# A change to a kernel

A Trainium2 kernel in Tile for eight cores. Each change is traced through the code before it is run; then its result is given, and at the end why.

## The reference

~~~python
import numpy as np
import jax
import jax.numpy as jnp
def _softmax(x, axis=-1):
    return jax.nn.softmax(x, axis=axis)
def _gelu(x):
    return jax.nn.gelu(x, approximate=True)
def _silu(x):
    return jax.nn.silu(x)
def _sigmoid(x):
    return jax.nn.sigmoid(x)
def _layernorm(x, axis=-1, eps=1e-05):
    m = jnp.mean(x, axis=axis, keepdims=True)
    v = jnp.var(x, axis=axis, keepdims=True)
    return (x - m) / jnp.sqrt(v + eps)
def _scatter_add(tgt, idx, src, axis=0):
    return tgt.at[idx].add(src)
def _segment_sum(src, seg, n):
    return jax.ops.segment_sum(src, seg, n)
kernel_name = 'mk_macaron_d1_jaxref_r4_95fe4b'
def setup_float32(seed: int=0):
    np.random.seed(seed)
    _w = jnp.asarray
    def _L0_attn_setup():
        import jax, jax.numpy as jnp
        import numpy as np
        import math
        D = 256
        H = 16
        DH = D // H
        def sinusoidal_pe(length, d):
            pos = jnp.arange(length, dtype=jnp.float32)[:, None]
            div = jnp.exp(jnp.arange(0, d, 2, dtype=jnp.float32) * (-math.log(10000.0) / d))
            ang = pos * div
            return jnp.stack([jnp.sin(ang), jnp.cos(ang)], axis=-1).reshape(length, d)
        def _relative_shift(pos_score):
            B, Hh, S1, S2 = pos_score.shape
            padded = jnp.concatenate([jnp.zeros((B, Hh, S1, 1), pos_score.dtype), pos_score], axis=-1)
            padded = padded.reshape(B, Hh, S2 + 1, S1)
            return padded[:, :, 1:].reshape(B, Hh, S1, S2)
        key = jax.random.key(0)
        ks = jax.random.split(key, 12)
        s = 0.02
        x = jax.random.normal(ks[0], (2, 512, D), dtype=jnp.float32)
        return {'x': x, 'ln_g': jnp.ones((D,), jnp.float32), 'ln_b': jnp.zeros((D,), jnp.float32), 'Wq': jax.random.normal(ks[1], (D, D), jnp.float32) * s, 'bq': jnp.zeros((D,), jnp.float32), 'Wk': jax.random.normal(ks[2], (D, D), jnp.float32) * s, 'bk': jnp.zeros((D,), jnp.float32), 'Wv': jax.random.normal(ks[3], (D, D), jnp.float32) * s, 'bv': jnp.zeros((D,), jnp.float32), 'Wp': jax.random.normal(ks[4], (D, D), jnp.float32) * s, 'Wo': jax.random.normal(ks[5], (D, D), jnp.float32) * s, 'bo': jnp.zeros((D,), jnp.float32), 'u_bias': jax.random.normal(ks[6], (H, DH), jnp.float32) * 0.05, 'v_bias': jax.random.normal(ks[7], (H, DH), jnp.float32) * 0.05}
    _L0_attn_in = _L0_attn_setup()
    def _L0_ffn_setup():
        import jax, jax.numpy as jnp
        import numpy as np
        D_MODEL = 256
        key = jax.random.key(0)
        k_x, k_w, k_a1, k_a2 = jax.random.split(key, 4)
        x = jax.random.normal(k_x, (4, 512, D_MODEL), dtype=jnp.float32)
        weight = jax.random.normal(k_w, (D_MODEL, D_MODEL), dtype=jnp.float32) * 0.02
        aux_weight1 = jax.random.normal(k_a1, (D_MODEL, D_MODEL), dtype=jnp.float32) * 0.02
        aux_weight2 = jax.random.normal(k_a2, (D_MODEL, D_MODEL), dtype=jnp.float32) * 0.02
        bias = jnp.zeros((D_MODEL,), dtype=jnp.float32)
        return {'x': x, 'weight': weight, 'aux_weight1': aux_weight1, 'aux_weight2': aux_weight2, 'bias': bias}
    _L0_ffn_in = _L0_ffn_setup()
    _d = {'L0_attn_x': _L0_attn_in['x'], 'L0_attn_ln_g': _L0_attn_in['ln_g'], 'L0_attn_ln_b': _L0_attn_in['ln_b'], 'L0_attn_Wq': _L0_attn_in['Wq'], 'L0_attn_bq': _L0_attn_in['bq'], 'L0_attn_Wk': _L0_attn_in['Wk'], 'L0_attn_bk': _L0_attn_in['bk'], 'L0_attn_Wv': _L0_attn_in['Wv'], 'L0_attn_bv': _L0_attn_in['bv'], 'L0_attn_Wp': _L0_attn_in['Wp'], 'L0_attn_Wo': _L0_attn_in['Wo'], 'L0_attn_bo': _L0_attn_in['bo'], 'L0_attn_u_bias': _L0_attn_in['u_bias'], 'L0_attn_v_bias': _L0_attn_in['v_bias'], 'L0_ffn_weight': _L0_ffn_in['weight'], 'L0_ffn_aux_weight1': _L0_ffn_in['aux_weight1'], 'L0_ffn_aux_weight2': _L0_ffn_in['aux_weight2'], 'L0_ffn_bias': _L0_ffn_in['bias']}
    _x0 = _d['L0_attn_x']
    _d['L0_attn_x'] = jax.random.normal(jax.random.fold_in(jax.random.key(0), 1), (8, 1024, 256), dtype=_x0.dtype)
    del _x0
    return _d
def reference_float32(L0_attn_x, L0_attn_ln_g, L0_attn_ln_b, L0_attn_Wq, L0_attn_bq, L0_attn_Wk, L0_attn_bk, L0_attn_Wv, L0_attn_bv, L0_attn_Wp, L0_attn_Wo, L0_attn_bo, L0_attn_u_bias, L0_attn_v_bias, L0_ffn_weight, L0_ffn_aux_weight1, L0_ffn_aux_weight2, L0_ffn_bias):
    def _L0_attn_ref(x, ln_g, ln_b, Wq, bq, Wk, bk, Wv, bv, Wp, Wo, bo, u_bias, v_bias):
        import jax, jax.numpy as jnp
        import numpy as np
        import math
        D = 256
        H = 16
        DH = D // H
        def sinusoidal_pe(length, d):
            pos = jnp.arange(length, dtype=jnp.float32)[:, None]
            div = jnp.exp(jnp.arange(0, d, 2, dtype=jnp.float32) * (-math.log(10000.0) / d))
            ang = pos * div
            return jnp.stack([jnp.sin(ang), jnp.cos(ang)], axis=-1).reshape(length, d)
        def _relative_shift(pos_score):
            B, Hh, S1, S2 = pos_score.shape
            padded = jnp.concatenate([jnp.zeros((B, Hh, S1, 1), pos_score.dtype), pos_score], axis=-1)
            padded = padded.reshape(B, Hh, S2 + 1, S1)
            return padded[:, :, 1:].reshape(B, Hh, S1, S2)
        B, S, Dm = x.shape
        dh = Dm // H
        scale = dh ** (-0.5)
        pe = sinusoidal_pe(S, Dm)
        mu = jnp.mean(x, axis=-1, keepdims=True)
        var = jnp.var(x, axis=-1, keepdims=True)
        xn = (x - mu) / jnp.sqrt(var + 1e-05) * ln_g + ln_b
        q = (xn @ Wq + bq).reshape(B, S, H, dh)
        k = (xn @ Wk + bk).reshape(B, S, H, dh)
        v = (xn @ Wv + bv).reshape(B, S, H, dh)
        p = (pe @ Wp).reshape(S, H, dh)
        content = jnp.einsum('bihd,bjhd->bhij', q + u_bias, k)
        pos = jnp.einsum('bihd,jhd->bhij', q + v_bias, p)
        pos = _relative_shift(pos)
        attn = jax.nn.softmax((content + pos) * scale, axis=-1)
        head = jnp.einsum('bhij,bjhd->bihd', attn, v).reshape(B, S, Dm)
        return head @ Wo + bo
    def _L0_ffn_ref(x, weight, aux_weight1, aux_weight2, bias):
        import jax, jax.numpy as jnp
        import numpy as np
        D_MODEL = 256
        h = jnp.einsum('btc,cd->btd', x, weight)
        h = jnp.einsum('btc,cd->btd', h, aux_weight1)
        h = jnp.einsum('btc,cd->btd', h, aux_weight2)
        return jnp.tanh(h + bias)
    x = L0_attn_x
    x = x + 0.5 * _L0_ffn_ref(_layernorm(x, axis=-1), L0_ffn_weight, L0_ffn_aux_weight1, L0_ffn_aux_weight2, L0_ffn_bias)
    x = x + _L0_attn_ref(_layernorm(x, axis=-1), L0_attn_ln_g, L0_attn_ln_b, L0_attn_Wq, L0_attn_bq, L0_attn_Wk, L0_attn_bk, L0_attn_Wv, L0_attn_bv, L0_attn_Wp, L0_attn_Wo, L0_attn_bo, L0_attn_u_bias, L0_attn_v_bias)
    x = x + 0.5 * _L0_ffn_ref(_layernorm(x, axis=-1), L0_ffn_weight, L0_ffn_aux_weight1, L0_ffn_aux_weight2, L0_ffn_bias)
    return x
_drawn_inputs = setup_float32
def setup_float32(seed=0):
    import zlib
    import numpy as np
    out = dict(_drawn_inputs(seed))
    spreads = {'L0_attn_ln_g': (1.0, 0.6),
     'L0_attn_ln_b': (0.0, 0.723),
     'L0_attn_bq': (0.0, 0.8),
     'L0_attn_bk': (0.0, 2.0),
     'L0_attn_bv': (0.0, 0.303),
     'L0_attn_bo': (0.0, 0.1),
     'L0_ffn_bias': (0.0, 0.1)}
    factors = {'L0_attn_Wq': 8.0,
     'L0_attn_Wk': 8.0,
     'L0_attn_Wv': 4.387,
     'L0_attn_Wp': 8.0,
     'L0_attn_u_bias': 8.0,
     'L0_attn_v_bias': 8.0}
    for name, (base, spread) in spreads.items():
        noise = np.random.default_rng([zlib.crc32(name.encode()), seed]).standard_normal(out[name].shape)
        drawn = base * np.exp(spread * noise) if base else spread * noise
        out[name] = jnp.asarray(drawn.astype(out[name].dtype))
    for name, factor in factors.items():
        out[name] = (out[name] * factor).astype(out[name].dtype)
    return out
def setup_inputs():
    return {k: jnp.asarray(v).astype(jnp.bfloat16) for k, v in setup_float32(0).items()}
def reference(**inputs):
    out = reference_float32(**{k: v.astype(jnp.float32) for k, v in inputs.items()})
    return jax.tree.map(lambda v: v.astype(jnp.bfloat16), out)
~~~

## The kernel

This version passes the check below.

~~~python
import math
import numpy as np
import concourse.bass as bass
from concourse import mybir
F32 = mybir.dt.float32
BF16 = mybir.dt.bfloat16
F16 = mybir.dt.float16
I32 = mybir.dt.int32
ALU = mybir.AluOpType
ACTF = mybir.ActivationFunctionType
AX = mybir.AxisListType
S = 1024
D = 256
H = 16
DH = 16
NF = 55
ROW_C = 2 * NF
ROW_SH = ROW_C + DH
NR = ROW_SH + 1
STAND_GAIN = 0.85
STAND_OFF = 31.0
EPS = 1e-5
def input_shard_spec():
    return {"L0_attn_x": (("core_a", "core_b", "hbm"), None, None)}
def _tables():
    w = np.exp(np.arange(0, D, 2) * (-math.log(10000.0) / D))
    m = np.arange(S)[:, None]
    pe = np.stack([np.sin(m * w), np.cos(m * w)], -1).reshape(S, D)
    nhi = 35
    nlo = NF - nhi
    lo = np.arange(nlo) / (nlo - 1) * w[nhi] * 1.05
    f = np.concatenate([w[:nhi], lo])
    def basis(t):
        t = np.asarray(t, np.float64)[:, None]
        return np.concatenate([np.cos(t * f), np.sin(t * f)], 1)
    B = basis(np.arange(S))
    u, s, vt = np.linalg.svd(B, full_matrices=False)
    X = vt.T @ ((s / (s**2 + 1e-6))[:, None] * (u.T @ pe))
    xt = np.zeros((D, 257))
    xt[:, : 2 * NF] = X.T
    xt[:, 128 : 128 + NF] = -X[NF:].T
    xt[:, 128 + NF : 128 + 2 * NF] = X[:NF].T
    xt[:, 256] = -(X.T @ basis([-1])[0])
    phi_l = np.zeros((128, S))
    phi_u = np.zeros((128, S))
    phi_l[: 2 * NF] = basis(np.arange(S) + S).T
    phi_u[: 2 * NF] = basis(np.arange(S)).T
    phi_l[ROW_SH] = phi_u[ROW_SH] = 1.0
    ctab = np.zeros((128, S))
    stab = np.zeros((128, S))
    r = (np.arange(S) + 1)[None, :] * f[:, None]
    ctab[: 2 * NF] = np.concatenate([np.cos(r), np.cos(r)])
    ctab[ROW_C:ROW_SH] = 1.0
    stab[: 2 * NF] = np.concatenate([np.sin(r), np.sin(r)])
    sela = np.zeros((128, 128))
    for hl in range(8):
        for d in range(DH):
            sela[hl * DH + d, ROW_C + d] = 1.0
    bmask = np.kron(np.eye(8), np.ones((DH, 1)))
    jj, ii = np.arange(128)[:, None], np.arange(128)[None, :]
    m1 = (ii == jj - 1).astype(np.float64)
    return dict(
        xt=xt.astype(np.float16), phi_l=phi_l.astype(np.float16), phi_u=phi_u.astype(np.float16),
        ctab=ctab.astype(np.float16), stab=stab.astype(np.float16), sela=sela.astype(np.float32),
        bmask=bmask.astype(np.float32), m1=m1.astype(np.float16),
        mu=(ii < jj).astype(np.uint16), ident=np.eye(128).astype(np.float16),
        row0=(jj == 0).astype(np.float32),
    )
def kernel(tc, ins, outs):
    nc = tc.nc
    out = outs[0]
    ins = {k: v[(slice(None),) * len(v.shape)] for k, v in ins.items()}
    T = _tables()
    dram = {k: nc.inline_tensor(v, name="cst_" + k)[:, :] for k, v in T.items()}
    with tc.sbuf_pool(name="const", bufs=1) as cp, \
         tc.sbuf_pool(name="work", bufs=2) as wp, \
         tc.sbuf_pool(name="ev", bufs=1) as ep, \
         tc.sbuf_pool(name="lp", bufs=3) as lp, \
         tc.sbuf_pool(name="pp", bufs=3) as pp, \
         tc.psum_pool(name="psc", bufs=2) as psc, \
         tc.psum_pool(name="psm", bufs=3) as psm, \
         tc.psum_pool(name="pacc", bufs=1) as pacc:
        def mtile(shape, dt=F32):
            return psm.tile(shape, dt, name="m", tag="m")
        x_sb = cp.tile([128, 8, D], BF16, name="x_sb")
        xv = ins["L0_attn_x"][0].rearrange("(t p) d -> p t d", p=128)
        for t in (4, 5, 6, 7, 0, 1, 2, 3):
            (nc.sync if t % 2 == 0 else nc.scalar).dma_start(out=x_sb[:, t, :], in_=xv[:, t, :])
        def wload(name, eng):
            w = cp.tile([128, 2, D], BF16, name="w_" + name)
            eng.dma_start(out=w[:], in_=ins[name].rearrange("(k p) n -> p k n", p=128))
            return w
        w0 = wload("L0_ffn_weight", nc.sync)
        w1 = wload("L0_ffn_aux_weight1", nc.scalar)
        w2 = wload("L0_ffn_aux_weight2", nc.sync)
        def cload(k, dt):
            a = T[k]
            tl = cp.tile(list(a.shape), dt, name="c_" + k)
            nc.gpsimd.dma_start(out=tl[:], in_=dram[k][:, :])
            return tl
        ident = cload("ident", F16)
        rows = cp.tile([1, 3, D], BF16, name="rows")
        for i, k in enumerate(("L0_ffn_bias", "L0_attn_bv", "L0_attn_bo")):
            nc.gpsimd.dma_start(out=rows[:, i, :], in_=ins[k].unsqueeze(0))
        vrow = cp.tile([12, 128], BF16, name="vrow")
        for i, k in enumerate(("L0_attn_ln_g", "L0_attn_ln_b", "L0_attn_bq", "L0_attn_bk")):
            nc.gpsimd.dma_start(out=vrow[2 * i : 2 * i + 2, :], in_=ins[k].rearrange("(k p) -> k p", p=128))
        nc.gpsimd.dma_start(out=vrow[8:10, :], in_=ins["L0_attn_v_bias"].rearrange("(k h) d -> k (h d)", k=2))
        nc.gpsimd.dma_start(out=vrow[10:12, :], in_=ins["L0_attn_u_bias"].rearrange("(k h) d -> k (h d)", k=2))
        uvr = cp.tile([16, 2, DH], BF16, name="uvr")
        nc.gpsimd.dma_start(out=uvr[:, 0, :], in_=ins["L0_attn_u_bias"][:, :])
        nc.gpsimd.dma_start(out=uvr[:, 1, :], in_=ins["L0_attn_v_bias"][:, :])
        wq = wload("L0_attn_Wq", nc.sync)
        wk = wload("L0_attn_Wk", nc.sync)
        wv = wload("L0_attn_Wv", nc.sync)
        wpp = wload("L0_attn_Wp", nc.sync)
        wo = wload("L0_attn_Wo", nc.sync)
        xt_sb = cp.tile([128, 2, 257], F16, name="xt_sb")
        nc.gpsimd.dma_start(out=xt_sb[:], in_=dram["xt"].rearrange("(k p) n -> p k n", p=128))
        bmask = cload("bmask", F32)
        sela = cload("sela", F32)
        ctab = cload("ctab", F16)
        stab = cload("stab", F16)
        m1 = cload("m1", F16)
        mu = cp.tile([128, 4, 128], mybir.dt.uint16, name="mu")
        for a in range(4):
            nc.gpsimd.dma_start(out=mu[:, a, :], in_=dram["mu"][:, :])
        row0 = cload("row0", F32)
        NK = 4
        KLU = [cp.tile([128, 2, S], F16, name=f"KLU{i}") for i in range(NK)]
        for i in range(NK):
            nc.sync.dma_start(out=KLU[i][:, 0, :], in_=dram["phi_l"][:, :])
            nc.sync.dma_start(out=KLU[i][:, 1, :], in_=dram["phi_u"][:, :])
        onesr = cp.tile([1, 128], BF16, name="onesr")
        nc.vector.memset(onesr[:], 1.0)
        identb = cp.tile([128, 128], BF16, name="identb")
        nc.vector.tensor_copy(out=identb[:], in_=ident[:])
        pt = mtile([128, 12], BF16)
        nc.tensor.transpose(pt[:], vrow[:], identb[0:12, 0:12])
        vcol = cp.tile([128, 12], F32, name="vcol")
        nc.vector.tensor_copy(out=vcol[:], in_=pt[:])
        G_, B_, BQ, BK, VB = (vcol[:, 2 * i : 2 * i + 2] for i in range(5))
        UB = vcol[:, 10:12]
        uvc = cp.tile([128, 2], F32, name="uvc")
        nc.vector.tensor_sub(out=uvc[:], in0=UB, in1=VB)
        bqv = cp.tile([128, 2], F32, name="bqv")
        nc.vector.tensor_add(out=bqv[:], in0=BQ, in1=VB)
        crf = cp.tile([16, DH], F32, name="crf")
        nc.vector.tensor_sub(out=crf[:], in0=uvr[:, 0, :], in1=uvr[:, 1, :])
        crr32 = cp.tile([16, 128], F32, name="crr32")
        nc.vector.memset(crr32[:], 0.0)
        nc.vector.tensor_copy(out=crr32[:, ROW_C : ROW_C + DH], in_=crf[:])
        ident32 = cp.tile([128, 128], F32, name="ident32")
        nc.vector.tensor_copy(out=ident32[:], in_=ident[:])
        pc = mtile([128, 16], F32)
        nc.tensor.transpose(pc[:], crr32[:], ident32[0:16, 0:16])
        crow = cp.tile([128, 16], F32, name="crow")
        nc.vector.tensor_copy(out=crow[:], in_=pc[:])
        w0T = cp.tile([128, 2, D], BF16, name="w0T")
        for a in range(2):
            pw = mtile([128, 2, 128], BF16)
            for k in range(2):
                nc.tensor.transpose(pw[:, k, :], w0[:, k, a * 128 : (a + 1) * 128], identb[:])
            nc.vector.tensor_copy(out=w0T[:, a, :], in_=pw[:].rearrange("p k n -> p (k n)"))
        def mm256(lhs, rhs, name):
            o = cp.tile([128, 2, D], BF16, name=name)
            for a in range(2):
                p = mtile([128, D])
                for k in range(2):
                    nc.tensor.matmul(p[:], lhsT=lhs[:, k, a * 128 : (a + 1) * 128], rhs=rhs[:, k, :], start=(k == 0), stop=(k == 1))
                nc.vector.tensor_copy(out=o[:, a, :], in_=p[:])
            return o
        w01T = mm256(w1, w0T, "w01T")
        wf = mm256(w01T, w2, "wf")
        GA = cp.tile([128, 2, 8, 128], F16, name="GA")
        GB = cp.tile([128, 2, 8, 128], F16, name="GB")
        wblk = cp.tile([128, 2, 8], F16, name="wblk")
        for kk in range(2):
            pg = mtile([128, 257])
            for k in range(2):
                nc.tensor.matmul(pg[:], lhsT=wpp[:, k, kk * 128 : (kk + 1) * 128], rhs=xt_sb[:, k, :], start=(k == 0), stop=(k == 1))
            ga = wp.tile([128, 128], F32, name="ga")
            gb = wp.tile([128, 129], F32, name="gb")
            nc.vector.tensor_add(out=ga[:], in0=pg[:, 0:128], in1=sela[:])
            nc.vector.tensor_copy(out=gb[:], in_=pg[:, 128:257])
            for hl in range(8):
                nc.gpsimd.tensor_scalar(out=GA[:, kk, hl, :], in0=ga[:], scalar1=bmask[:, hl : hl + 1], scalar2=None, op0=ALU.mult)
                nc.gpsimd.tensor_scalar(out=GB[:, kk, hl, :], in0=gb[:, 0:128], scalar1=bmask[:, hl : hl + 1], scalar2=None, op0=ALU.mult)
            nc.vector.tensor_scalar(out=wblk[:, kk, :], in0=bmask[:], scalar1=gb[:, 128:129], scalar2=None, op0=ALU.mult)
        def rsqrt(dst, var, n, a, b):
            v = wp.tile([128, n], F32, name=f"rv{n}")
            nc.vector.tensor_scalar(out=v[:], in0=var, scalar1=a, scalar2=b, op0=ALU.mult, op1=ALU.add)
            sh = wp.tile([128, n], I32, name=f"rs{n}")
            nc.vector.tensor_scalar(out=sh[:], in0=v[:].bitcast(I32), scalar1=1, scalar2=None, op0=ALU.logical_shift_right)
            y = wp.tile([128, n], F32, name=f"ry{n}")
            nc.vector.tensor_scalar(out=y[:].bitcast(I32), in0=sh[:], scalar1=-1.0, scalar2=float(0x5F3759DF), op0=ALU.mult, op1=ALU.add)
            tmp = wp.tile([128, n], F32, name=f"rt{n}")
            for it in range(3):
                nc.vector.tensor_mul(out=tmp[:], in0=y[:], in1=y[:])
                nc.vector.tensor_mul(out=tmp[:], in0=tmp[:], in1=v[:])
                nc.vector.tensor_scalar(out=tmp[:], in0=tmp[:], scalar1=-0.5, scalar2=1.5, op0=ALU.mult, op1=ALU.add)
                nc.vector.tensor_mul(out=(dst if it == 2 else y[:]), in0=y[:], in1=tmp[:])
        def stats(src, mv):
            st = wp.tile([128, 6], F32, name="bnst")
            nc.vector.bn_stats(out=st[:], in_=src)
            nc.vector.bn_aggr(out=mv, in_=st[:])
        def ffn(xhatT_src, p):
            for k in range(2):
                nc.tensor.matmul(p, lhsT=xhatT_src[:, k, :], rhs=wf[:, k, :], start=(k == 0), stop=False)
            nc.tensor.matmul(p, lhsT=onesr[:], rhs=rows[:, 0, :], start=False, stop=True)
        def transposed(src, idt, dt, name):
            p = mtile([128, 2, 128], dt)
            for k in range(2):
                nc.tensor.transpose(p[:, k, :], src[:, k * 128 : (k + 1) * 128], idt[:])
            o = wp.tile([128, 2, 128], dt, name=name)
            return p, o
        x1 = cp.tile([128, 8, D], F32, name="x1")
        xnT = cp.tile([128, 2, S + 1], F16, name="xnT")
        for half in (1, 0):
            ts = range(4 * half, 4 * half + 4)
            mv = wp.tile([128, 4, 2], F32, name="mv")
            rs = wp.tile([128, 4], F32, name="rs")
            for t in ts:
                stats(x_sb[:, t, :], mv[:, t % 4, :])
            rsqrt(rs[:], mv[:, :, 1], 4, 1.0, EPS)
            for t in ts:
                xh = wp.tile([128, D], BF16, name="xh")
                nc.vector.tensor_scalar(out=xh[:], in0=x_sb[:, t, :], scalar1=mv[:, t % 4, 0:1], scalar2=rs[:, t % 4 : t % 4 + 1], op0=ALU.subtract, op1=ALU.mult)
                p, xhT = transposed(xh, identb, BF16, "xhT")
                nc.scalar.copy(out=xhT[:], in_=p[:])
                ph = mtile([128, D])
                ffn(xhT, ph[:])
                th = wp.tile([128, D], F32, name="th")
                nc.scalar.activation(out=th[:], in_=ph[:], func=ACTF.Tanh)
                nc.vector.scalar_tensor_tensor(out=x1[:, t, :], in0=th[:], scalar=0.5, in1=x_sb[:, t, :], op0=ALU.mult, op1=ALU.add)
            mv2 = wp.tile([128, 4, 2], F32, name="mv2")
            rs2 = wp.tile([128, 4], F32, name="rs2")
            for t in ts:
                stats(x1[:, t, :], mv2[:, t % 4, :])
            rsqrt(rs2[:], mv2[:, :, 1], 4, 1.0 + EPS, EPS * EPS)
            for t in ts:
                xh = wp.tile([128, D], F16, name="xh2")
                nc.vector.tensor_scalar(out=xh[:], in0=x1[:, t, :], scalar1=mv2[:, t % 4, 0:1], scalar2=rs2[:, t % 4 : t % 4 + 1], op0=ALU.subtract, op1=ALU.mult)
                p = mtile([128, 2, 128], F16)
                for k in range(2):
                    nc.tensor.transpose(p[:, k, :], xh[:, k * 128 : (k + 1) * 128], ident[:])
                for k in range(2):
                    nc.scalar.activation(out=xnT[:, k, t * 128 : (t + 1) * 128], in_=p[:, k, :], func=ACTF.Identity, scale=G_[:, k : k + 1], bias=B_[:, k : k + 1])
        qvT = cp.tile([128, 2, S], F16, name="qvT")
        kT = cp.tile([128, 2, S], F16, name="kT")
        V = cp.tile([128, 8, H, DH + 1], BF16, name="V")
        nc.vector.memset(V[:].rearrange("p t h d -> p (t h d)"), 1.0)
        kmv = cp.tile([128, 2, 2], F32, name="kmv")
        krs = cp.tile([128, 2], F32, name="krs")
        kap = cp.tile([128, 2, H], F16, name="kap")
        nc.vector.memset(kap[:].rearrange("p a b -> p (a b)"), 0.0)
        mrow = cp.tile([H, S], F16, name="mrow")
        for half in (1, 0):
            sl = slice(half * 512, half * 512 + 512)
            pk = []
            for kk in range(2):
                p = mtile([128, 512])
                for k in range(2):
                    nc.tensor.matmul(p[:], lhsT=wk[:, k, kk * 128 : (kk + 1) * 128], rhs=xnT[:, k, sl], start=(k == 0), stop=(k == 1))
                if half == 1:
                    stats(p[:], kmv[:, kk, :])
                nc.vector.tensor_scalar(out=kT[:, kk, sl], in0=p[:], scalar1=kmv[:, kk, 0:1], scalar2=None, op0=ALU.subtract)
            if half == 1:
                rsqrt(krs[:], kmv[:, :, 1], 2, 1.0, 1e-12)
                nc.vector.tensor_mul(out=krs[:], in0=krs[:], in1=kmv[:, :, 1])
                for kk in range(2):
                    nc.vector.tensor_scalar(out=kap[:, kk, 8 * kk : 8 * kk + 8], in0=bmask[:], scalar1=krs[:, kk : kk + 1], scalar2=STAND_GAIN, op0=ALU.mult, op1=ALU.mult)
            pm = mtile([H, 512])
            for kk in range(2):
                p = mtile([128, 512])
                for k in range(2):
                    nc.tensor.matmul(p[:], lhsT=wq[:, k, kk * 128 : (kk + 1) * 128], rhs=xnT[:, k, sl], start=(k == 0), stop=(k == 1))
                nc.vector.tensor_scalar(out=qvT[:, kk, sl], in0=p[:], scalar1=bqv[:, kk : kk + 1], scalar2=None, op0=ALU.add)
                qa = wp.tile([128, 512], F16, name="qa")
                nc.scalar.activation(out=qa[:], in_=qvT[:, kk, sl], func=ACTF.Abs, bias=uvc[:, kk : kk + 1])
                nc.tensor.matmul(pm[:], lhsT=kap[:, kk, :], rhs=qa[:], start=(kk == 0), stop=(kk == 1))
            nc.vector.tensor_scalar(out=mrow[:, sl], in0=pm[:], scalar1=-1.0, scalar2=-4.0 * STAND_OFF, op0=ALU.mult, op1=ALU.add)
            for t in range(4 * half, 4 * half + 4):
                p = mtile([128, D])
                for k in range(2):
                    nc.tensor.matmul(p[:], lhsT=xnT[:, k, t * 128 : (t + 1) * 128], rhs=wv[:, k, :], start=(k == 0), stop=False)
                nc.tensor.matmul(p[:], lhsT=onesr[:], rhs=rows[:, 1, :], start=False, stop=True)
                nc.vector.tensor_copy(out=V[:, t, :, 0:DH], in_=p[:].rearrange("p (h d) -> p h d", h=H))
        pe_ = mtile([128, 8, H])
        for J in range(8):
            for kk in range(2):
                nc.tensor.matmul(pe_[:, J, kk * 8 : kk * 8 + 8], lhsT=qvT[:, kk, J * 128 : (J + 1) * 128], rhs=wblk[:, kk, :], start=(J == 0 and kk == 0), stop=True, skip_group_check=True)
        ne = cp.tile([128, 8, H], F16, name="ne")
        nc.vector.tensor_copy(out=ne[:], in_=pe_[:])
        ec = cp.tile([128, 8, H], F16, name="ec")
        nc.vector.tensor_scalar(out=ec[:], in0=pe_[:], scalar1=row0[:, 0:1], scalar2=None, op0=ALU.mult)
        zs = cp.tile([128, H], F16, name="zs")
        nc.vector.memset(zs[:], 0.0)
        CH = ((4, 4), (0, 4))
        cstate = {}
        class Unit:
            pass
        units = []
        for ci, (I0, n) in enumerate(CH):
            for h in range(H):
                u = Unit()
                u.ci, u.I0, u.n, u.h, u.kk, u.hl = ci, I0, n, h, h // 8, h % 8
                u.idx = len(units)
                u.sl = slice(I0 * 128, (I0 + n) * 128)
                runs = []
                for J in range(8):
                    jd = min(max(J - I0, 0), n)
                    if jd > 0:
                        runs.append((J, 1, 0, jd))
                    lo = jd + 1 if 0 <= J - I0 < n else jd
                    if lo < n:
                        runs.append((J, 0, lo, n))
                u.tiles, pos = [], 0
                for J, up, x0, x1_ in runs:
                    while x0 < x1_:
                        b = pos % 4
                        w = min(x1_ - x0, 4 - b)
                        if pos % 8 == 0:
                            u.tiles.append([])
                        u.tiles[-1].append((J, up, x0, w, pos % 8, n + pos))
                        pos += w
                        x0 += w
                units.append(u)
        def chunk(ci):
            if ci not in cstate:
                c = Unit()
                I0, n = CH[ci]
                c.HO = wp.tile([128, 4, D], F16, name="HO")
                c.groups = {}
                cstate[ci] = c
            return cstate[ci]
        def prep(u):
            c = chunk(u.ci)
            W = u.n * 128
            g = u.h // 4
            if g not in c.groups:
                LA = lp.tile([128, 4, 514], F16, name="LA")
                UA = lp.tile([128, 4, 512], F16, name="UA")
                nc.gpsimd.dma_start(out=LA[ROW_SH : ROW_SH + 1, :, 0:W], in_=mrow[4 * g : 4 * g + 4, u.sl])
                nc.gpsimd.dma_start(out=UA[ROW_SH : ROW_SH + 1, :, 0:W], in_=mrow[4 * g : 4 * g + 4, u.sl])
                c.groups[g] = (LA, UA)
            LA, UA = c.groups[g]
            u.L, u.U = LA[:, u.h % 4, :], UA[:, u.h % 4, :]
            L, U, h = u.L, u.U, u.h
            u.K = KLU[u.idx % NK]
            par = slice(u.hl * DH, u.hl * DH + DH)
            nc.sync.dma_start(out=u.K[ROW_C : ROW_C + DH, :, :], in_=kT[par, u.kk, :].unsqueeze(1).to_broadcast([DH, 2, S]))
            pa = mtile([128, 512])
            pb = mtile([128, 512])
            nc.tensor.matmul(pa[:, 0:W], lhsT=GA[:, u.kk, u.hl, :], rhs=qvT[:, u.kk, u.sl], start=True, stop=True)
            nc.tensor.matmul(pb[:, 0:W], lhsT=GB[:, u.kk, u.hl, :], rhs=qvT[:, u.kk, u.sl], start=True, stop=True)
            t1 = wp.tile([128, 512], F16, name="t1")
            t2 = wp.tile([128, 512], F16, name="t2")
            nc.gpsimd.tensor_copy(out=L[0:ROW_SH, W : W + 1], in_=zs[0:ROW_SH, h : h + 1])
            nc.vector.scalar_tensor_tensor(out=t1[:, 0:W], in0=pa[:, 0:W], scalar=crow[:, h : h + 1], in1=ctab[:, u.sl], op0=ALU.add, op1=ALU.mult)
            nc.vector.tensor_mul(out=t2[:, 0:W], in0=pb[:, 0:W], in1=stab[:, u.sl])
            nc.vector.tensor_add(out=L[0:ROW_SH, 0:W], in0=t1[0:ROW_SH, 0:W], in1=t2[0:ROW_SH, 0:W])
            nc.sync.dma_start(out=U[0:ROW_C, 0:W], in_=L[0:ROW_C, 1 : W + 1])
            nc.sync.dma_start(out=U[ROW_C:ROW_SH, 0:W], in_=L[ROW_C:ROW_SH, 0:W])
            if u.ci + 1 < len(CH):
                nc.gpsimd.tensor_copy(out=zs[0:ROW_SH, h : h + 1], in_=L[0:ROW_SH, 0:1])
            u.dg = wp.tile([128, 4, 128], F16, name="dg")
            nc.gpsimd.tensor_tensor(out=u.dg[:, 0 : u.n, :], in0=m1[:].unsqueeze(1).to_broadcast([128, u.n, 128]), in1=ne[:, u.I0 : u.I0 + u.n, h : h + 1].to_broadcast([128, u.n, 128]), op=ALU.mult)
        def diag_mm(u):
            n = u.n
            uw = mtile([128, 4, 128])
            u.dw = mtile([128, 4, 128])
            for jd in range(n):
                J = u.I0 + jd
                nc.tensor.matmul(uw[:, jd, :], lhsT=u.K[0:NR, 1, J * 128 : (J + 1) * 128], rhs=u.U[0:NR, jd * 128 : (jd + 1) * 128], start=(jd == 0), stop=False, skip_group_check=True)
            nc.tensor.matmul(uw[:, 0:n, :].rearrange("p a b -> p (a b)"), lhsT=ident[:], rhs=u.dg[:, 0:n, :].rearrange("p a b -> p (a b)"), start=False, stop=True, skip_group_check=True)
            for jd in range(n):
                J = u.I0 + jd
                nc.tensor.matmul(u.dw[:, jd, :], lhsT=u.K[0:NR, 0, J * 128 : (J + 1) * 128], rhs=u.L[0:NR, jd * 128 : (jd + 1) * 128], start=(jd == 0), stop=True, skip_group_check=True)
            nc.vector.copy_predicated(u.dw[:, 0:n, :], mu[:, 0:n, :], uw[:, 0:n, :])
            u.P = pp.tile([128, 32, 128], BF16, name="P")
        def diag_exp(u):
            nc.scalar.activation(out=u.P[:, 0 : u.n, :], in_=u.dw[:, 0 : u.n, :], func=ACTF.Exp, scale=0.25)
            return (u, [(u.I0 + jd, jd, jd) for jd in range(u.n)], True, False)
        def score(u, k):
            sc = psc.tile([128, 8, 128], F32, name="sc")
            seen = set()
            pv = []
            for J, up, x0, w, pos, slot in u.tiles[k]:
                b = pos // 4
                o = sc[:, pos : pos + w, :].rearrange("p a b -> p (a b)")
                rhs = (u.U if up else u.L)[0:NR, x0 * 128 : (x0 + w) * 128]
                corr = up and x0 <= J - 1 - u.I0 < x0 + w
                nc.tensor.matmul(o, lhsT=u.K[0:NR, up, J * 128 : (J + 1) * 128], rhs=rhs, start=b not in seen, stop=not corr, skip_group_check=True)
                seen.add(b)
                if corr:
                    nc.tensor.matmul(o[:, w * 128 - 1 : w * 128], lhsT=ident[:], rhs=ec[:, J, u.h : u.h + 1], start=False, stop=True, skip_group_check=True)
                pv += [(J, x0 + i, slot + i) for i in range(w)]
            nb = sum(t[3] for t in u.tiles[k])
            s0 = u.tiles[k][0][5]
            nc.scalar.activation(out=u.P[:, s0 : s0 + nb, :], in_=sc[:, 0:nb, :], func=ACTF.Exp, scale=0.25)
            return (u, pv, False, k == len(u.tiles) - 1)
        def pv_mm(item):
            u, blocks, first, last = item
            if first:
                u.acc = pacc.tile([128, 4, DH + 1], F32, name="acc")
            for q, (J, it, slot) in enumerate(blocks):
                nc.tensor.matmul(u.acc[:, it, :], lhsT=u.P[:, slot, :], rhs=V[:, J, u.h, :], start=(first and q == 0), stop=last, skip_group_check=True)
            if last:
                n, h = u.n, u.h
                rec = wp.tile([128, 4, 1], F32, name="rec")
                nc.vector.reciprocal(out=rec[:, 0:n, :], in_=u.acc[:, 0:n, DH : DH + 1])
                nc.vector.tensor_mul(out=cstate[u.ci].HO[:, 0:n, h * DH : (h + 1) * DH], in0=u.acc[:, 0:n, 0:DH], in1=rec[:, 0:n, :].to_broadcast([128, n, DH]))
                if h == H - 1:
                    work.extend(tail(u.ci))
        def tail(ci):
            I0, n = CH[ci]
            HO = cstate[ci].HO
            x2 = wp.tile([128, 4, D], F32, name="x2")
            mv = wp.tile([128, 4, 2], F32, name="mv")
            rs = wp.tile([128, 4], F32, name="rs")
            yt = wp.tile([128, 4, D], BF16, name="yt")
            st = {}
            def t1(it):
                p = mtile([128, 2, 128], F16)
                for k in range(2):
                    nc.tensor.transpose(p[:, k, :], HO[:, it, k * 128 : (k + 1) * 128], ident[:])
                st[it] = wp.tile([128, 2, 128], F16, name="hT")
                nc.vector.tensor_copy(out=st[it][:], in_=p[:])
            def t2(it):
                hT = st[it]
                po = mtile([128, D])
                for k in range(2):
                    nc.tensor.matmul(po[:], lhsT=hT[:, k, :], rhs=wo[:, k, :], start=(k == 0), stop=False)
                nc.tensor.matmul(po[:], lhsT=onesr[:], rhs=rows[:, 2, :], start=False, stop=True)
                nc.vector.tensor_add(out=x2[:, it, :], in0=po[:], in1=x1[:, I0 + it, :])
                stats(x2[:, it, :], mv[:, it, :])
            def t3():
                rsqrt(rs[:, 0:n], mv[:, 0:n, 1], n, 1.0, EPS)
            def t4(it):
                xh = wp.tile([128, D], BF16, name="xh")
                nc.vector.tensor_scalar(out=xh[:], in0=x2[:, it, :], scalar1=mv[:, it, 0:1], scalar2=rs[:, it : it + 1], op0=ALU.subtract, op1=ALU.mult)
                p, xhT = transposed(xh, identb, BF16, "xhT")
                nc.vector.tensor_copy(out=xhT[:], in_=p[:])
                st[it] = xhT
            def t5(it):
                ph = mtile([128, D])
                ffn(st[it], ph[:])
                th = wp.tile([128, D], F32, name="th")
                nc.scalar.activation(out=th[:], in_=ph[:], func=ACTF.Tanh)
                nc.vector.scalar_tensor_tensor(out=yt[:, it, :], in0=th[:], scalar=0.5, in1=x2[:, it, :], op0=ALU.mult, op1=ALU.add)
            def t6():
                every = ep.tile([128, 8, 4 * D], BF16, name="every")
                ev = every[:, :, 0 : n * D]
                with tc.collective(replica_groups=[list(range(8))], shared_outs=[ev], sems=1) as cc:
                    (recv,) = cc.sems
                    cc.remote_dma_broadcast_einops(ev, yt[:, 0:n, :].rearrange("p t d -> p (t d)"), remote_sem=recv, repeat="R p f -> S p R f")
                    cc.wait_inc(recv, 16, acquire=[ev])
                for r in range(8):
                    nc.sync.dma_start(
                        out=out[r, I0 * 128 : (I0 + n) * 128, :].rearrange("(t p) d -> p t d", p=128),
                        in_=ev[:, r, :].rearrange("p (t d) -> p t d", t=n))
            f = []
            for it in range(n):
                f.append(lambda it=it: t1(it))
                f.append(lambda it=it: t2(it))
            f.append(t3)
            for it in range(n):
                f.append(lambda it=it: t4(it))
                f.append(lambda it=it: t5(it))
            f.append(t6)
            return f
        work = []
        lag = []
        E = mybir.EngineType
        with tc.manual_schedule(engines={E.PE, E.Activation, E.DVE}):
            N = len(units)
            for i in range(3):
                prep(units[i])
            diag_mm(units[0])
            lag.append(diag_exp(units[0]))
            for i, u in enumerate(units):
                K = len(u.tiles)
                for k in range(K):
                    lag.append(score(u, k))
                    if k == 0 and i + 1 < N:
                        diag_mm(units[i + 1])
                    if k == 1 and i + 3 < N:
                        prep(units[i + 3])
                    if k == K - 1 and i + 1 < N:
                        lag.append(diag_exp(units[i + 1]))
                    while len(lag) > 2:
                        pv_mm(lag.pop(0))
                    if k >= 2 and work:
                        work.pop(0)()
            while lag:
                pv_mm(lag.pop(0))
            while work:
                work.pop(0)()
~~~

## The check

Each version is built for the chip and then run in the instruction-level simulator with its race detector on. The run must end, and the outputs must be finite and agree with the reference within bounds. A version can fail by a data race, a semaphore race, a deadlock, NaN or inf, wrong values, a read of memory that it has not written, or a refusal by the build. The simulator fills memory that was never written with NaN and refuses most reads of bytes that still belong to an earlier tile. Tile gives a tile its slot at its first write; tiles of one tag take their slots in the order in which the code first writes them, while other ready work may be reordered; a deadlock over slots is found when the kernel is built.

## Change 1, to the kernel above

~~~diff
--- before.py
+++ after.py
@@ -36,11 +36,9 @@
     B = basis(np.arange(S))
     u, s, vt = np.linalg.svd(B, full_matrices=False)
     X = vt.T @ ((s / (s**2 + 1e-6))[:, None] * (u.T @ pe))
-    xt = np.zeros((D, 257))
+    xt = np.zeros((D, 129))
     xt[:, : 2 * NF] = X.T
-    xt[:, 128 : 128 + NF] = -X[NF:].T
-    xt[:, 128 + NF : 128 + 2 * NF] = X[:NF].T
-    xt[:, 256] = -(X.T @ basis([-1])[0])
+    xt[:, 128] = -(X.T @ basis([-1])[0])
     phi_l = np.zeros((128, S))
     phi_u = np.zeros((128, S))
     phi_l[: 2 * NF] = basis(np.arange(S) + S).T
@@ -51,7 +49,7 @@
     r = (np.arange(S) + 1)[None, :] * f[:, None]
     ctab[: 2 * NF] = np.concatenate([np.cos(r), np.cos(r)])
     ctab[ROW_C:ROW_SH] = 1.0
-    stab[: 2 * NF] = np.concatenate([np.sin(r), np.sin(r)])
+    stab[: 2 * NF] = np.concatenate([-np.sin(r), np.sin(r)])
     sela = np.zeros((128, 128))
     for hl in range(8):
         for d in range(DH):
@@ -76,6 +74,7 @@
          tc.sbuf_pool(name="work", bufs=2) as wp, \
          tc.sbuf_pool(name="ev", bufs=1) as ep, \
          tc.sbuf_pool(name="lp", bufs=3) as lp, \
+         tc.sbuf_pool(name="tp", bufs=3) as tp, \
          tc.sbuf_pool(name="pp", bufs=3) as pp, \
          tc.psum_pool(name="psc", bufs=2) as psc, \
          tc.psum_pool(name="psm", bufs=3) as psm, \
@@ -115,7 +114,7 @@
         wv = wload("L0_attn_Wv", nc.sync)
         wpp = wload("L0_attn_Wp", nc.sync)
         wo = wload("L0_attn_Wo", nc.sync)
-        xt_sb = cp.tile([128, 2, 257], F16, name="xt_sb")
+        xt_sb = cp.tile([128, 2, 129], F16, name="xt_sb")
         nc.gpsimd.dma_start(out=xt_sb[:], in_=dram["xt"].rearrange("(k p) n -> p k n", p=128))
         bmask = cload("bmask", F32)
         sela = cload("sela", F32)
@@ -173,20 +172,18 @@
         w01T = mm256(w1, w0T, "w01T")
         wf = mm256(w01T, w2, "wf")
         GA = cp.tile([128, 2, 8, 128], F16, name="GA")
-        GB = cp.tile([128, 2, 8, 128], F16, name="GB")
         wblk = cp.tile([128, 2, 8], F16, name="wblk")
         for kk in range(2):
-            pg = mtile([128, 257])
+            pg = mtile([128, 129])
             for k in range(2):
                 nc.tensor.matmul(pg[:], lhsT=wpp[:, k, kk * 128 : (kk + 1) * 128], rhs=xt_sb[:, k, :], start=(k == 0), stop=(k == 1))
             ga = wp.tile([128, 128], F32, name="ga")
-            gb = wp.tile([128, 129], F32, name="gb")
+            gb = wp.tile([128, 1], F32, name="gb")
             nc.vector.tensor_add(out=ga[:], in0=pg[:, 0:128], in1=sela[:])
-            nc.vector.tensor_copy(out=gb[:], in_=pg[:, 128:257])
+            nc.vector.tensor_copy(out=gb[:], in_=pg[:, 128:129])
             for hl in range(8):
                 nc.gpsimd.tensor_scalar(out=GA[:, kk, hl, :], in0=ga[:], scalar1=bmask[:, hl : hl + 1], scalar2=None, op0=ALU.mult)
-                nc.gpsimd.tensor_scalar(out=GB[:, kk, hl, :], in0=gb[:, 0:128], scalar1=bmask[:, hl : hl + 1], scalar2=None, op0=ALU.mult)
-            nc.vector.tensor_scalar(out=wblk[:, kk, :], in0=bmask[:], scalar1=gb[:, 128:129], scalar2=None, op0=ALU.mult)
+            nc.vector.tensor_scalar(out=wblk[:, kk, :], in0=bmask[:], scalar1=gb[:, 0:1], scalar2=None, op0=ALU.mult)
         def rsqrt(dst, var, n, a, b):
             v = wp.tile([128, n], F32, name=f"rv{n}")
             nc.vector.tensor_scalar(out=v[:], in0=var, scalar1=a, scalar2=b, op0=ALU.mult, op1=ALU.add)
@@ -351,33 +348,38 @@
             par = slice(u.hl * DH, u.hl * DH + DH)
             nc.sync.dma_start(out=u.K[ROW_C : ROW_C + DH, :, :], in_=kT[par, u.kk, :].unsqueeze(1).to_broadcast([DH, 2, S]))
             pa = mtile([128, 512])
-            pb = mtile([128, 512])
             nc.tensor.matmul(pa[:, 0:W], lhsT=GA[:, u.kk, u.hl, :], rhs=qvT[:, u.kk, u.sl], start=True, stop=True)
-            nc.tensor.matmul(pb[:, 0:W], lhsT=GB[:, u.kk, u.hl, :], rhs=qvT[:, u.kk, u.sl], start=True, stop=True)
-            t1 = wp.tile([128, 512], F16, name="t1")
-            t2 = wp.tile([128, 512], F16, name="t2")
+            u.ta = tp.tile([128, 512], F16, name="ta")
+            u.tb = tp.tile([128, 512], F16, name="tb")
+            nc.vector.tensor_scalar(out=u.ta[:, 0:W], in0=pa[:, 0:W], scalar1=crow[:, h : h + 1], scalar2=None, op0=ALU.add)
+            nc.sync.dma_start(out=u.tb[0:NF, 0:W], in_=u.ta[NF:ROW_C, 0:W])
+            nc.sync.dma_start(out=u.tb[NF:ROW_C, 0:W], in_=u.ta[0:NF, 0:W])
+            nc.vector.tensor_mul(out=L[0:ROW_SH, 0:W], in0=u.ta[0:ROW_SH, 0:W], in1=ctab[0:ROW_SH, u.sl])
             nc.gpsimd.tensor_copy(out=L[0:ROW_SH, W : W + 1], in_=zs[0:ROW_SH, h : h + 1])
-            nc.vector.scalar_tensor_tensor(out=t1[:, 0:W], in0=pa[:, 0:W], scalar=crow[:, h : h + 1], in1=ctab[:, u.sl], op0=ALU.add, op1=ALU.mult)
-            nc.vector.tensor_mul(out=t2[:, 0:W], in0=pb[:, 0:W], in1=stab[:, u.sl])
-            nc.vector.tensor_add(out=L[0:ROW_SH, 0:W], in0=t1[0:ROW_SH, 0:W], in1=t2[0:ROW_SH, 0:W])
+            u.dg = tp.tile([128, 4, 128], F16, name="dg")
+            nc.gpsimd.tensor_tensor(out=u.dg[:, 0 : u.n, :], in0=m1[:].unsqueeze(1).to_broadcast([128, u.n, 128]), in1=ne[:, u.I0 : u.I0 + u.n, h : h + 1].to_broadcast([128, u.n, 128]), op=ALU.mult)
+        def prep2(u):
+            L, U, W, h = u.L, u.U, u.n * 128, u.h
+            nc.vector.tensor_mul(out=u.tb[0:ROW_C, 0:W], in0=u.tb[0:ROW_C, 0:W], in1=stab[0:ROW_C, u.sl])
+            nc.vector.tensor_add(out=L[0:ROW_C, 0:W], in0=L[0:ROW_C, 0:W], in1=u.tb[0:ROW_C, 0:W])
             nc.sync.dma_start(out=U[0:ROW_C, 0:W], in_=L[0:ROW_C, 1 : W + 1])
             nc.sync.dma_start(out=U[ROW_C:ROW_SH, 0:W], in_=L[ROW_C:ROW_SH, 0:W])
             if u.ci + 1 < len(CH):
                 nc.gpsimd.tensor_copy(out=zs[0:ROW_SH, h : h + 1], in_=L[0:ROW_SH, 0:1])
-            u.dg = wp.tile([128, 4, 128], F16, name="dg")
-            nc.gpsimd.tensor_tensor(out=u.dg[:, 0 : u.n, :], in0=m1[:].unsqueeze(1).to_broadcast([128, u.n, 128]), in1=ne[:, u.I0 : u.I0 + u.n, h : h + 1].to_broadcast([128, u.n, 128]), op=ALU.mult)
-        def diag_mm(u):
+        def diag_up(u):
             n = u.n
-            uw = mtile([128, 4, 128])
+            u.uw = mtile([128, 4, 128])
+            for jd in range(n):
+                J = u.I0 + jd
+                nc.tensor.matmul(u.uw[:, jd, :], lhsT=u.K[0:NR, 1, J * 128 : (J + 1) * 128], rhs=u.U[0:NR, jd * 128 : (jd + 1) * 128], start=(jd == 0), stop=True, skip_group_check=True)
+            nc.vector.tensor_add(out=u.uw[:, 0:n, :], in0=u.uw[:, 0:n, :], in1=u.dg[:, 0:n, :])
+        def diag_lo(u):
+            n = u.n
             u.dw = mtile([128, 4, 128])
             for jd in range(n):
                 J = u.I0 + jd
-                nc.tensor.matmul(uw[:, jd, :], lhsT=u.K[0:NR, 1, J * 128 : (J + 1) * 128], rhs=u.U[0:NR, jd * 128 : (jd + 1) * 128], start=(jd == 0), stop=False, skip_group_check=True)
-            nc.tensor.matmul(uw[:, 0:n, :].rearrange("p a b -> p (a b)"), lhsT=ident[:], rhs=u.dg[:, 0:n, :].rearrange("p a b -> p (a b)"), start=False, stop=True, skip_group_check=True)
-            for jd in range(n):
-                J = u.I0 + jd
                 nc.tensor.matmul(u.dw[:, jd, :], lhsT=u.K[0:NR, 0, J * 128 : (J + 1) * 128], rhs=u.L[0:NR, jd * 128 : (jd + 1) * 128], start=(jd == 0), stop=True, skip_group_check=True)
-            nc.vector.copy_predicated(u.dw[:, 0:n, :], mu[:, 0:n, :], uw[:, 0:n, :])
+            nc.vector.copy_predicated(u.dw[:, 0:n, :], mu[:, 0:n, :], u.uw[:, 0:n, :])
             u.P = pp.tile([128, 32, 128], BF16, name="P")
         def diag_exp(u):
             nc.scalar.activation(out=u.P[:, 0 : u.n, :], in_=u.dw[:, 0 : u.n, :], func=ACTF.Exp, scale=0.25)
@@ -475,21 +477,28 @@
         E = mybir.EngineType
         with tc.manual_schedule(engines={E.PE, E.Activation, E.DVE}):
             N = len(units)
-            for i in range(3):
+            for i in range(4):
                 prep(units[i])
-            diag_mm(units[0])
+                if i:
+                    prep2(units[i - 1])
+            diag_up(units[0])
+            diag_lo(units[0])
             lag.append(diag_exp(units[0]))
             for i, u in enumerate(units):
                 K = len(u.tiles)
                 for k in range(K):
                     lag.append(score(u, k))
                     if k == 0 and i + 1 < N:
-                        diag_mm(units[i + 1])
-                    if k == 1 and i + 3 < N:
-                        prep(units[i + 3])
+                        diag_up(units[i + 1])
+                    if k == 1 and i + 1 < N:
+                        diag_lo(units[i + 1])
+                    if k == 2 and i + 4 < N:
+                        prep(units[i + 4])
+                    if k == 3 and i + 3 < N:
+                        prep2(units[i + 3])
                     if k == K - 1 and i + 1 < N:
                         lag.append(diag_exp(units[i + 1]))
-                    while len(lag) > 2:
+                    while len(lag) > (3 if k == K - 1 else 2):
                         pv_mm(lag.pop(0))
                     if k >= 2 and work:
                         work.pop(0)()
~~~

### Trace

1. Hunks in order.
   - `xt` shrinks from 257 to 129 columns, and the -1 column moves to index 128.
   - The first half of `stab` is negated.
   - A pool `tp` (bufs=3) is added.
   - `xt_sb`, `pg` and `gb` shrink; `GB` goes.
   - `prep` loses `pb`, `t1` and `t2`. It gains `u.ta` and `u.tb` (tags ta, tb) and two partition-swapping DMAs. `dg` moves to `tp`.
   - `prep2` takes the second product, the sum, the `U` DMAs and the `zs` update.
   - `diag_mm` splits into `diag_up` and `diag_lo`. The identity matmul on `dg` becomes a Vector add in PSUM.
   - The schedule moves prep to `i + 4` at k==2, prep2 to `i + 3` at k==3, and sets a lag limit of 3 at the last k.

2. Is the rotation algebra kept? The old `pb` rows 0..54 were -X[55:110] and rows 55..109 were X[0:55], times +sin. Now `u.tb[0:NF]` takes `u.ta[NF:ROW_C]` and meets -sin; `u.tb[NF:ROW_C]` takes rows 0..54 and meets +sin. `crow` is nonzero only on rows 110..125, because `crr32` is zero elsewhere, so `ta` equals `pa` on rows 0..109. Rows 110..125 keep ctab = 1 and formerly met stab = 0. The values agree.

3. Widths: `pg` has 129 columns. `pg[:, 0:128]` feeds `ga`, and xt columns 110..127 are zero as before. `pg[:, 128:129]` feeds `gb`, and `wblk` reads `gb[:, 0:1]`. Each name is written before it is read.

4. Operands: `tensor_scalar` reads PSUM `pa` and writes SBUF `ta`. The muls and adds on `tb` and `L` all start at partition 0, so both inputs share a quadrant. `tensor_add` on `u.uw` has one PSUM input and one SBUF input (`dg`) and writes fp32 to PSUM. The Trainium skill's PSUM page allows at most one PSUM tensor input to a Vector instruction, and this keeps to it. identᵀ·dg equals dg, so the sum is the same.

5. PSUM bits in `diag_up`: start at jd=0 clears the bank, and jd=1..3 write disjoint columns with clear bits, so they overwrite. The Vector add follows all four matmuls through tile dependencies on one tile. Closed by `start=(jd == 0)`.

6. Slots of tag m (3 banks): at k=0 `uw` is taken; at k=1 `dw`. `copy_predicated` then ends `uw`. At k=2 `pa` and a tail item each take a bank and let it go through Vector or ScalarE work of the same step. `dw` is held to `diag_exp` at k=3. Two free banks remain beside `dw`, so no instruction waits on a later one. Banks total 3 + 4 + 1 = 8.

7. Slots in `tp`.
   - `dg`: in the preamble four preps run with bufs=3, so dg(3) needs dg(0) freed by `diag_up(units[0])`. That Vector add needs K, U and dg of unit 0 only, and nothing ahead of it in PE or Vector order reads dg(3). GpSimd stalls, then goes on.
   - In steady state, prep(i+4) at k=2 finds i+2 and i+3 live, as i+1 was read at k=0. Three slots suffice.
   - `tb`: prep(i+4) finds only i+3 live. `ta` is finished inside its own prep.
   - Space: tp adds 9 KiB per partition; GB, t1, t2, the old dg and gb give back more.

8. Coverage: the preamble does prep 0..3 and prep2 0..2. Unit i=0 does prep(4) and prep2(3). i=27 does prep(31) and prep2(30); i=28 does prep2(31). Each unit gets both once. `zs`: prep2(0..15) writes it, and prep(16) comes at i=12, k=2, reading column 0, long after prep2(0). prep(31) at i=27 reads column 15, written by prep2(15) at i=12.

9. `LA`/`UA` (bufs=3): prep(4) at i=0 opens group 1 while group 0 is live; each further group opens four units later. Two are live at most.

10. The key tiles are a ring of four: `NK = 4`, `u.K = KLU[u.idx % NK]`. prep writes `u.K[ROW_C : ROW_C + DH, :, :]` from `kT`. Formerly prep(i+3) wrote (i+3)%4, which differs from i%4. Now prep(i+4) writes KLU[(i+4)%4] = KLU[i%4], the tile of the unit being scored. Are all reads of unit i's keys in front of that write?

11. Count of tiles, I0=4, n=4: J=0..3 give 4 blocks each, 16. J=4 gives 3; J=5 gives 1 + 2; J=6 gives 2 + 1; J=7 gives 3. The total is 28, so tiles open at pos 0, 8, 16, 24 and K = 4. For I0=0: J=0..3 give 12 and J=4..7 give 16, again 28 and K = 4. Hence k runs 0..3, and `score(u, 3)` exists.

12. First trip, i=0: at k=2 the code runs `score(u, 2)`, then `if k == 2 and i + 4 < N: prep(units[4])`, whose DMA overwrites rows 110..125 of KLU[0], both halves, with head 4's keys. At k=3, `score(u, 3)` reads `u.K[0:NR, up, J * 128 : ...]` of KLU[0] for pos 24..27: J=6 lower (x0=3) and J=7 upper (three blocks). Tile dependencies follow code order: the DMA waits for scores 0..2 and score 3 waits for the DMA. The access is ordered, so there is no race, but the keys belong to head 4.

13. Middle trip, i=16 (chunk 1, head 0): prep(20) puts head 4's keys in KLU[0], and score 3 reads J=7 against all four query blocks. Last affected trip i=27: prep(31) overwrites KLU[3] before its score 3. Units 28..31 escape, since i+4 = 32 fails the test. So 28 of 32 units have 4 of 32 blocks computed with the wrong head's content term.

14. Could this overflow instead? The shift row `mrow` stays the unit's own and still subtracts 124 before scale 0.25, so exponents start 31 below zero. Another head's keys have like magnitude, and P is bf16. Finite results are expected. The content term is strongly scaled by the set-up (Wq and Wk times 8), so wrong keys move the softmax plainly.

15. The lag limit of 3 at k=3 only delays PV. P has three slots, and `acc` of the next unit starts after the last item of the previous one, in order.

16. Weighing: rotation, slots, PSUM and operands hold. The certain fault on every schedule is the reuse of the four-deep `KLU` ring one score tile too early; it is ordered and silent. The forecast is finite outputs that differ from the reference.

Verdict before the run: it gives wrong values (chance of passing: 4 in 100).

### Result

The version gave wrong values.

~~~text
AssertionError: relative error 2.905684e-01 > 2e-2
assert 0.2905684177382021 < 0.02
~~~

## Trying a fix

Steps 10 to 13 found this fault: prep(i+4) at k == 2 refills KLU[i % 4] before `score(u, 3)`. The 0.2905684377182021 against 0.02 fits their 28 units with foreign keys. Five tiles cure it and leave prep at k == 2.

~~~diff
--- before.py
+++ after.py
@@ -126,5 +126,5 @@
             nc.gpsimd.dma_start(out=mu[:, a, :], in_=dram["mu"][:, :])
         row0 = cload("row0", F32)
-        NK = 4
+        NK = 5
         KLU = [cp.tile([128, 2, S], F16, name=f"KLU{i}") for i in range(NK)]
         for i in range(NK):
~~~

With five tiles, prep(i+4) writes the tile of unit i-1, whose scores are all issued, so units i to i+3 keep their keys. The loop over `NK` fills both basis halves and the ones row of the fifth tile. It costs 4 KiB per partition; a recount gives about 178 KiB of roughly 208 KiB. No tag count changes. The remaining risk is a fault that the wrong keys hid, such as the rounding of the split rotation. Chance of passing: 93 in 100.

The patched version passed the check.

The run confirms that five key tiles remove the wrong values under this check; the patched version was not run on a chip. The patch cures the fault by giving the longer prefetch its own tile, adds no order, and keeps the whole change. It gives up 4 KiB per partition. "about 178 KiB" is off: the printed tiles, each padded to 32 bytes, add up to about 175 KiB, still below 208. No other place needs mending.

## Why change 1 failed

A hand-indexed ring must be deeper than the prefetch distance when the refill is written before the last read of the current unit. Here the distance became 4 with `NK = 4`, and `score(u, 3)` still stood after the refill. Before the change `prep(units[i + 3])` filled the one tile that unit i-1 had finished with, which protected these lines. Tile keeps the order written between conflicting accesses to one tile, so the overwrite was ordered and no race was reported. A chip would compute the same wrong scores (not run).

The trace in hindsight. The deciding steps hold: 10 raised the ring question, 11 supplied `K` = 4 and the blocks at pos 24..27, and 12 placed the write between `score(u, 2)` and `score(u, 3)`. A recount gives the same 28 blocks for either chunk, 28 affected units, 9 KiB for `tp` and eight PSUM banks. Step 14 rested partly on a guess, "Another head's keys have like magnitude"; the result settles only that the check stopped on a finite relative error. The patched version keeps the rotation, the `tp` slots, the Vector add on `u.uw` and the lag limit, and passes, which supports what steps 2 to 9 and 15 concluded about them.

To carry over. When a prefetch over a hand-indexed ring is moved further ahead, compare the new distance with the ring's depth and find the last read of the current unit in code order. Tile orders such an overwrite without reporting it.
